# A change to a kernel

A Trainium2 kernel in raw Bass. Each change is traced through the code before it is run; then its result is given, and at the end why.

## The inputs

From the reference program:

~~~python
kernel_name = 'mk_gnn_resnorm_d1_gnn_r8_823984'
_drawn_inputs = setup_inputs
def setup_inputs(seed: int=0):
    np.random.seed(seed)
    _w = jnp.asarray
    def _rec_inputs():
        import jax
        import jax.numpy as jnp
        _gk = jax.random.key(seed)
        x = -0.000202 + 1 * jax.random.normal(jax.random.fold_in(_gk, 1), (6250, 128), jnp.float32)
        src = jax.random.randint(jax.random.fold_in(_gk, 2), (100000,), 0, 6250, jnp.int32)
        dst = jax.random.randint(jax.random.fold_in(_gk, 3), (100000,), 0, 6250, jnp.int32)
        _o = jnp.argsort(dst, stable=True)
        src = src[_o]
        dst = dst[_o]
        edge_attr_128 = -8.16379e-05 + 0.999858 * jax.random.normal(jax.random.fold_in(_gk, 12), (100000, 128), jnp.float32)
        return (x, src, dst, edge_attr_128)
    x, src, dst, edge_attr_128 = _rec_inputs()
    def _L0_gnn_setup():
        import jax, jax.numpy as jnp
        import numpy as np
        N_NODES = 6250
        N_EDGES = 100000
        D = 128
        RRELU_SLOPE = (1.0 / 8.0 + 1.0 / 3.0) / 2.0
        def _layer(h, edge_feats, src, dst, deg, iso, Wn, Ws, Wi, num_nodes):
            msg = (h[src] + edge_feats) @ Wn.T
            agg = jax.ops.segment_sum(msg, dst, num_segments=num_nodes)
            agg = agg / jnp.maximum(deg, 1.0)[:, None]
            self_msg = jnp.where(iso[:, None], h @ Wi.T, h @ Ws.T)
            x = agg + self_msg
            return jnp.where(x >= 0, x, RRELU_SLOPE * x)
        key = jax.random.key(seed)
        ks = jax.random.split(key, 10)
        s = 1.0 / np.sqrt(D)
        return {'node_feats': jax.random.normal(ks[0], (N_NODES, D), dtype=jnp.float32), 'edge_feats': jax.random.normal(ks[1], (N_EDGES, D), dtype=jnp.float32), 'src': jax.random.randint(ks[2], (N_EDGES,), 0, N_NODES, dtype=jnp.int32), 'dst': jax.random.randint(ks[3], (N_EDGES,), 0, N_NODES, dtype=jnp.int32), 'Wn0': jax.random.uniform(ks[4], (D, D), jnp.float32, -s, s), 'Ws0': jax.random.uniform(ks[5], (D, D), jnp.float32, -s, s), 'Wi0': jax.random.uniform(ks[6], (D, D), jnp.float32, -s, s), 'Wn1': jax.random.uniform(ks[7], (D, D), jnp.float32, -s, s), 'Ws1': jax.random.uniform(ks[8], (D, D), jnp.float32, -s, s), 'Wi1': jax.random.uniform(ks[9], (D, D), jnp.float32, -s, s)}
    _L0_gnn_all = _L0_gnn_setup()
    _L0_gnn_in = {k: v for k, v in _L0_gnn_all.items() if k in ('Wn0', 'Ws0', 'Wi0', 'Wn1', 'Ws1', 'Wi1')}
    del _L0_gnn_all
    return {'x': x, 'src': src, 'dst': dst, 'edge_attr_128': edge_attr_128, 'L0_gnn_Wn0': _L0_gnn_in['Wn0'], 'L0_gnn_Ws0': _L0_gnn_in['Ws0'], 'L0_gnn_Wi0': _L0_gnn_in['Wi0'], 'L0_gnn_Wn1': _L0_gnn_in['Wn1'], 'L0_gnn_Ws1': _L0_gnn_in['Ws1'], 'L0_gnn_Wi1': _L0_gnn_in['Wi1']}
def setup_inputs(seed=0):
    import zlib
    import numpy as np
    out = dict(_drawn_inputs(seed))
    spreads = {}
    factors = {}
    for name, (base, spread) in spreads.items():
        noise = np.random.default_rng([zlib.crc32(name.encode()), seed]).standard_normal(out[name].shape)
        drawn = base * np.exp(spread * noise) if base else spread * noise
        out[name] = jnp.asarray(drawn.astype(out[name].dtype))
    for name, factor in factors.items():
        out[name] = (out[name] * factor).astype(out[name].dtype)
    return out
~~~

## The kernel

This version passes the check below. Parts that the changes do not touch are left out, as marked.

~~~python
import concourse.bass as bass
from concourse import mybir
from contextlib import ExitStack
def gnn_resnorm_kernel(nc, x_rows, x_cols, src, dst, edges, wn0, ws0, wi0, wn1, ws1, wi1, out):
    f32, i32, i16 = mybir.dt.float32, mybir.dt.int32, mybir.dt.int16
    bf16, f16 = mybir.dt.bfloat16, mybir.dt.float16
    ALU, ACT, AX = mybir.AluOpType, mybir.ActivationFunctionType, mybir.AxisListType
    EPS = 1e-5
    SLOPE = (1.0 / 8.0 + 1.0 / 3.0) / 2.0
    P = 128
    D = x_rows.shape[1]
    N = out.shape[0]
    SRC_TILES = -(-N // P)
    COLS = x_rows.shape[0]
    TRIO = 3 * P
    TRIOS = COLS // TRIO
    CHUNKS = src.shape[1]
    SUB = 4
    SLOTS = 4
    GC = SUB * SLOTS
    GROUPS = CHUNKS // GC
    STEPS = GROUPS // 3
    SC = 3 * GC
    W = 64
    PAIRS = GC // 2
    WP = 24
    CODES = SRC_TILES * WP
    BANKS = 3
    PIECE = CODES // BANKS
# ... lines 30 to 37 left out
    assert COLS == TRIOS * TRIO and PIECE <= 512 and CHUNKS % GENERAL == 0
    ORDER = [("gather", SUB * j, j) for j in range(SLOTS)]
    for j in range(SLOTS):
        ORDER += [("count", GC + SUB * j, j), ("gather", 2 * GC + SUB * j, j)]
    SW = len(ORDER)
    LAST = ORDER[:SLOTS]
    ALL_WINDOWS = GROUPS * SLOTS
    GATHERED = (2 * STEPS + 1) * SLOTS
    x_parts_rows = nc.dram_tensor("x_parts_rows", (COLS, PARTS * D), bf16, kind="Internal").ap()
    h_parts_rows = nc.dram_tensor("h_parts_rows", (COLS, PARTS * D), bf16, kind="Internal").ap()
    h_cols = nc.dram_tensor("h_cols", (P, COLS), f32, kind="Internal").ap()
    ctx = ExitStack()
    with ctx:
        def sb(name, shape, dt=f32):
            return ctx.enter_context(nc.sbuf_tensor(name, shape, dt))
        def sem(name):
            return ctx.enter_context(nc.semaphore(name))
        EDGE, ROW, DEG = range(3)
        sums = sb("sums", [P, 3, COLS])
        x_stage = sums[:, DEG, 0:SRC_TILES * D].rearrange("p (t d) -> p t d", d=D)
        h_parts = sb("h_parts", [P, SRC_TILES, PARTS, D], bf16)
        counts = sb("counts", [P, PAIRS, CODES], bf16)
        tables = counts[:, :, :].rearrange("p a b -> p (a b)").bitcast(f32)
        TABLES = tables.shape[1] // CHUNKS
        dst_f, dst_raw, scratch_a, scratch_b, first_dst, src_raw = (
            tables[:, i * CHUNKS:(i + 1) * CHUNKS] for i in range(TABLES))
# ... lines 64 to 70 stand in the diff
        pair_i = sb("pair_i", [1, STEPS, PAIRS], i32)
        bad = sb("bad", [P, 1])
        general = sb("general", [1, 1], i32)
        ones = sb("ones", [P, P])
        ones_b = sb("ones_b", [P, P], bf16)
        zeros = sb("zeros", [P, TRIO], bf16)
        column = sb("column", [P, P], bf16)
        codes = sb("codes", [P, CODES], f16)
        ident = sb("ident", [P, P])
        idx = sb("idx", [P, GC], i32)
        rows = sb("rows", [P, GC, PARTS * D], bf16)
        feats = sb("feats", [P, RING * SUB, D])
        feats_rest = sb("feats_rest", [P, RING * SUB, D])
        feats_last = sb("feats_last", [P, RING * SUB, D], bf16)
# ... lines 85 to 97 stand in the diff
        row_parts = sb("row_parts", [P, 3, PARTS, D], bf16)
        turned = sb("turned", [P, TRIO])
        x_trio = turned
# ... lines 101 to 105 left out
        def bank(name, n=1):
            return ctx.enter_context(nc.psum_tensor(name, [P, n, 512], f32))
        ps_win = [bank(f"ps_win{i}") for i in range(2)]
# ... lines 109 to 115 stand in the diff
        iotas_made = sem("iotas_made")
        setup_step = sem("setup_step")
        bases_spread = sem("bases_spread")
        pairs_spread = sem("pairs_spread")
        bad_counted = sem("bad_counted")
        setup_done = sem("setup_done")
# ... lines 122 to 128 left out
        onehot_ready = {kind: sem(f"onehot_{kind}_ready") for kind in ("gather", "count")}
        rows_gathered = [sem(f"rows_gathered{j}") for j in range(SLOTS)]
        feats_loaded = [sem(f"feats_loaded{j}") for j in range(RING)]
        rest_made = sem("rest_made")
# ... lines 133 to 139 stand in the diff
        pair_added = sem("pair_added")
        pool_step = sem("pool_step")
        dve_step = sem("dve_step")
        pe_step = sem("pe_step")
        act_step = sem("act_step")
        rel_ready = sem("rel_ready")
# ... lines 146 to 159 stand in the diff
        last_part_made = sem("last_part_made")
        parts_stored = sem("parts_stored")
        h_turned = sem("h_turned")
        turned_kept = sem("turned_kept")
# ... lines 164 to 178 left out
        def at(v, n=1):
            return bass.ds(v, n)
        def zero(v):
            return isinstance(v, int) and v == 0
# ... lines 183 to 186 left out
        def windows_before(layer, s, general_path=False):
# ... lines 188 to 193 left out
        def _(sp):
# ... lines 195 to 198 left out
            sp.wait_ge(setup_step, 1)
            for r in (0, P + SRC_TILES * P):
                sp.dma_start(x_parts_rows[r:r + P, :], zeros[:, :]).then_inc(x_parts_stored, 16)
            sp.dma_start(src_raw.bitcast(i32), src[:, :]).then_inc(src_loaded, 16)
            for k, w in enumerate((wn0, ws0, wi0, wn1, ws1, wi1)):
                sp.dma_start(wts[:, k, :], w[:, :]).then_inc(wts_loaded, 16)
# ... lines 205 to 212 left out
            def load_feats(chunk, slot, n=SUB):
                sp.dma_start(feats[:, SUB * slot:SUB * slot + n, :],
                             edges[:, at(chunk, n), :]).then_inc(feats_loaded[slot], 16)
            def load_h(layer, u):
# ... lines 217 to 219 left out
                sp.dma_start(h_in[:, :], (x_cols, h_cols)[layer][:, at(u * TRIO, TRIO)]).then_inc(h_loaded, 16)
            def load_x(u):
                if not zero(u):
                    sp.wait_ge(res_made, u)
                sp.dma_start(x_trio[:, :].rearrange("p (t d) -> p t d", d=D),
                             by_tile(x_rows[at(u * TRIO, TRIO), :])).then_inc(x_loaded, 16)
            def step(s):
                for k in range(SW):
                    sp.wait_ge(window_summed, s * SW + k + 1)
# ... lines 229 to 232 left out
            sp.wait_ge(setup_done, 1)
            flag = load_flag(mybir.EngineType.SP)
            with sp.If(flag == 0):
# ... lines 236 to 240 left out
                sp.wait_ge(window_summed, STEPS * SW + 1)
                load_feats(STEPS * SC + LAST[3][1], 3 % RING)
                load_h(0, STEPS)
                sp.wait_ge(parts_stored, 16 * TRIOS)
                sp.wait_ge(turned_stored, 16 * TRIOS)
                sp.wait_ge(group_multiplied, STEPS)
# ... lines 247 to 250 left out
            with sp.Else():
                with sp.Fori(0, ROUNDS) as r:
                    sp.wait_ge(window_summed, r * TRIED + 1)
# ... lines 254 to 258 left out
                sp.wait_ge(turned_stored, 16 * TRIOS)
# ... lines 260 to 265 left out
        def _(pool):
# ... lines 267 to 274 left out
            def gather(table, n, j):
                pool.wait_ge(idx_ready, n + 1)
                pool.sem_inc(pool_step, 1)
# ... lines 278 to 281 left out
            def layers(windows, slots):
                for layer, table in enumerate((x_parts_rows, h_parts_rows)):
                    if layer == 0:
                        pool.wait_ge(x_parts_stored, 16 * (CUTS + 2))
                    else:
                        pool.wait_ge(parts_stored, 16 * TRIOS)
                    pool.sem_inc(pool_step, 1)
# ... lines 289 to 291 left out
            pool.wait_ge(setup_done, 1)
# ... lines 293 to 298 left out
        def _(dve):
            def setup(ins):
                ins.then_inc(setup_step, 1)
                done[0] += 1
                return done[0]
# ... lines 304 to 312 left out
            dve.wait_ge(setup_step, n_dst)
# ... lines 314 to 317 left out
            n_bases = setup(nc.vector.tensor_scalar(pair_f[0:1, :, :], first, float(COLS - P - WP), None, ALU.min))
            dve.wait_ge(setup_step, n_bases)
            setup(nc.vector.tensor_scalar(base_i[0:1, :], base_f[0:1, :], float(P), None, ALU.add))
            setup(nc.vector.tensor_scalar(pair_i[0:1, :, :], pair_f[0:1, :, :], float(P), None, ALU.add))
# ... lines 322 to 333 left out
            nc.vector.memset(sums[:, DEG, :], 0.0).then_inc(degrees_cleared, 1)
            dve.wait_ge(iotas_made, 4)
            setup(nc.vector.tensor_single_scalar(ident[:, :], agg[:, 0:P], 0.0, ALU.is_equal))
            dve.wait_ge(bases_spread, 1)
            dst_w = dst_f.rearrange("p (s c) -> p s c", c=SUB)
            rel_f = scratch_a.rearrange("p (s c) -> p s c", c=SUB)
            setup(nc.vector.tensor_tensor(rel_f, dst_w,
                                          ps_node[:, 0, 0:ALL_WINDOWS].unsqueeze(2).to_broadcast([P, ALL_WINDOWS, SUB]),
                                          ALU.subtract))
# ... lines 343 to 348 stand in the diff
            setup(nc.vector.tensor_tensor(scratch_b, dst_f, first_dst, ALU.is_lt))
            dve.wait_ge(setup_step, n + 1)
            setup(nc.vector.tensor_tensor(first_dst, dst_raw, scratch_b, ALU.max))
            dve.wait_ge(pairs_spread, 1)
            def of_counted(t):
                return t[:, 0:STEPS * SC].rearrange("p (s c) -> p s c", c=SC)[:, :, GC:2 * GC]
# ... lines 355 to 361 stand in the diff
            n = setup(nc.vector.tensor_tensor(rel_p.rearrange("p (q c) -> p q c", c=2),
                                              rel_p.rearrange("p (q c) -> p q c", c=2), pair_base, ALU.subtract))
            dve.wait_ge(setup_step, n)
            out_p = scratch_b[:, 0:STEPS * GC]
            n = setup(nc.vector.tensor_single_scalar(out_p, rel_p, float(WP), ALU.is_ge))
            dve.wait_ge(setup_step, n)
            n = setup(nc.vector.scalar_tensor_tensor(out_p, rel_p, 0.0, out_p, ALU.is_lt, ALU.max))
            dve.wait_ge(setup_step, n)
            n = setup(nc.vector.tensor_tensor(first_dst[:, 0:STEPS * GC], first_dst[:, 0:STEPS * GC], out_p, ALU.max))
            dve.wait_ge(setup_step, n)
            n_bad = setup(nc.vector.reduce_max(bad[:, :], first_dst, AX.X))
            dve.wait_ge(src_loaded, 16)
            src_i = src_raw.bitcast(i32)
            setup(nc.vector.tensor_scalar(src_idx[:, :], src_i, float(P), None, ALU.add))
            part_i = dst_raw.bitcast(i32)
            n = setup(nc.vector.tensor_single_scalar(part_i, src_i, 7, ALU.logical_shift_right))
            dve.wait_ge(setup_step, n)
            n = setup(nc.vector.tensor_copy(scratch_b, part_i))
            dve.wait_ge(setup_step, n)
            setup(nc.vector.tensor_single_scalar(part_i, src_i, P - 1, ALU.bitwise_and))
# ... lines 382 to 391 stand in the diff
            dve.wait_ge(bad_counted, 1)
            nc.vector.tensor_scalar(general[0:1, 0:1], ps_node[0:1, 0, 256:257], 1.0, None, ALU.min).then_inc(setup_done, 1)
            def place_indices(chunk, j):
                nc.vector.tensor_copy(idx[:, SUB * j:SUB * (j + 1)], src_idx[:, at(chunk, SUB)]).then_inc(idx_ready, 1)
            def make_onehot(kind, chunk, j):
                nc.vector.tensor_tensor(onehot[kind][:, SUB * j:SUB * (j + 1), :],
# ... lines 398 to 412 stand in the diff
                nc.vector.tensor_tensor(feats_rest[:, c, :], feats[:, c, :], upper(feats[:, c, :]),
                                        ALU.subtract).then_inc(rest_made, 1)
# ... lines 415 to 417 left out
            def add_window(layer, kind, col, ps):
                if layer:
                    what = slice(ROW, ROW + 1)
                elif kind == "gather":
                    what = slice(EDGE, DEG + 1)
                else:
                    what = slice(EDGE, DEG + 1, 2)
                s = sums[:, what, at(col, W)]
                p = ps[:, 0, 0:3 * W].rearrange("p (k w) -> p k w", w=W)[:, what, :]
                return nc.vector.tensor_tensor(s, s, p, ALU.add)
            def node_inputs(layer, u):
                n = layer * TRIOS + u
                trio = at(u * TRIO, TRIO)
                deg = sums[:, DEG, trio]
                if not zero(n):
                    dve.wait_ge(node_out, n)
# ... lines 434 to 468 stand in the diff
                    dve.wait_ge(last_part_made, u)
                nc.vector.tensor_tensor(h_rest[:, :], h_row[:, :], upper(h_row[:, :]),
                                        ALU.subtract).then_inc(h_rest_made, 1)
                dve.wait_ge(h_rest_made, u + 1)
                if not zero(u):
                    dve.wait_ge(parts_stored, 16 * u)
                nc.vector.tensor_tensor(row_parts[:, :, 2, :], h_rest[:, :].rearrange("p (t d) -> p t d", d=D),
                                        upper(h_rest[:, :]).rearrange("p (t d) -> p t d", d=D),
                                        ALU.subtract).then_inc(last_part_made, 1)
            def statistics(u):
                dve.wait_ge(h_made, TRIOS + u + 1)
                dve.wait_ge(x_loaded, 16 * (u + 1))
                if zero(u):
                    dve.wait_ge(last_part_made, TRIOS)
                else:
                    dve.wait_ge(out_stored, 16 * u)
                nc.vector.tensor_tensor(res[:, :], h_row[:, :], x_trio[:, :], ALU.add).then_inc(res_made, 1)
                dve.wait_ge(res_made, u + 1)
                for t in range(3):
                    nc.vector.bn_stats(stats[:, t, :], res[:, t * D:(t + 1) * D]).then_inc(stats_made, 1)
                dve.wait_ge(stats_made, 3 * (u + 1))
                dve.sem_inc(dve_step, 1)
                for t in range(3):
                    nc.vector.bn_aggr(mv[:, t, :], stats[:, t, :]).then_inc(mv_made, 1)
            def normalize(u):
                dve.wait_ge(std_made, u + 1)
                nc.vector.reciprocal(rstd[:, :], std[:, :]).then_inc(rstd_made, 1)
                dve.wait_ge(rstd_made, u + 1)
                dve.wait_ge(mv_made, 3 * (u + 1))
                for t in range(3):
                    r = res[:, t * D:(t + 1) * D]
                    nc.vector.tensor_scalar(r, r, mv[:, t, 0:1], rstd[:, t:t + 1],
                                            ALU.subtract, ALU.mult).then_inc(y_made, 1)
            def load_columns(table, first, n, most):
                return nc.values_load_multi_w_load_instructions(
                    table[0:1, at(first, n)], (mybir.EngineType.DVE,), min_val=P, max_val=most,
                    skip_runtime_bounds_check_because="the setup keeps the bases within the columns")[1]
            pair_base_of = pair_i[0:1, :, :].rearrange("o s q -> o (s q)")
            def step(layer, s, u=None, last=False):
                if u is not None:
# ... lines 509 to 512 left out
                    dve.wait_ge(pair_added, (layer * STEPS + s) * PAIRS)
                    node_inputs(layer, u)
                ws = order(layer, None if last else s)
                bases = load_columns(base_i, s * 3 * SLOTS, SLOTS if last else 3 * SLOTS, COLS - W)
                before = windows_before(layer, s)
                for k, (kind, chunk, j) in enumerate(ws):
                    n = before + k
                    dve.wait_ge(window_summed, n + 1)
                    if not zero(n):
# ... lines 522 to 528 stand in the diff
                            make_onehot(kind, chunk, j)
                    else:
                        ahead = s * SC + chunk + 2 * GC if chunk < GC else (s + 1) * SC + chunk - 2 * GC
                        place_indices(ahead, j)
                        make_onehot(kind, ahead, j)
                    if layer == 0 and not (last and k >= len(ws) - RING + 1):
                        uses, slot = divmod(k + RING - 1, RING)
                        cut_feats(n + RING - 1, slot, s * (SW // RING) + uses)
# ... lines 537 to 543 stand in the diff
                            cut_h(u)
                        else:
                            statistics(u)
                    if u is not None and k == 1 and layer:
                        normalize(u)
                if not last:
                    g = layer * STEPS + s
                    cols = load_columns(pair_base_of, s * PAIRS, PAIRS, COLS - WP)
                    dve.wait_ge(group_multiplied, g + 1)
                    dve.wait_ge(window_added, before + len(ws))
                    for q in range(PAIRS):
                        r = sums[:, ROW, at(cols[q], WP)]
                        if not (zero(g) and q == 0):
                            dve.wait_ge(pair_added, g * PAIRS + q)
                        nc.vector.tensor_tensor(r, r, ps_dense[:, 0, q * WP:(q + 1) * WP],
                                                ALU.add).then_inc(pair_added, 1)
# ... lines 560 to 567 left out
            def tried_round(layer, r):
                before = (layer * ROUNDS + r) * TRIED
                dve.wait_ge(window_summed, before + 1)
                dve.wait_ge(rel_ready, before + layer * ROUNDS + r + 1)
                nc.vector.tensor_copy(idx[:, 0:GENERAL], src_idx[:, at(r * GENERAL, GENERAL)]).then_inc(idx_ready, 2)
                nc.vector.tensor_scalar(rel_w[:, :], dst_f[:, at(r * GENERAL, GENERAL)], float(P), None,
                                        ALU.add).then_inc(rel_ready, 1)
# ... lines 575 to 577 left out
                with dve.Fori(0, TRIED) as w:
                    n = before + w
                    dve.wait_ge(window_summed, n + 1)
                    dve.wait_ge(rel_ready, n + layer * ROUNDS + r + 2)
                    for k in range(GENERAL):
                        last = nc.vector.tensor_scalar(onehot["gather"][:, k, :], column[:, 0:W], rel_w[:, k:k + 1],
                                                       None, ALU.is_equal)
                    last.then_inc(onehot_ready["gather"], 1)
                    dve.wait_ge(onehot_ready["gather"], n + 1)
                    nc.vector.tensor_scalar(rel_w[:, :], rel_w[:, :], float(W), None,
                                            ALU.subtract).then_inc(rel_ready, 1)
                    dve.wait_ge(window_summed, n + 2)
                    add_window(layer, "gather", w * W, ps_win[0]).then_inc(window_added, 1)
            dve.wait_ge(setup_done, 1)
            flag = load_flag(mybir.EngineType.DVE)
            with dve.If(flag == 0):
# ... lines 594 to 604 stand in the diff
                    step(layer, 0)
                    with dve.Fori(1, STEPS) as s:
                        step(layer, s, u=s - 1)
                    step(layer, STEPS, u=STEPS - 1, last=True)
                    dve.wait_ge(window_added, ALL_WINDOWS + layer * GATHERED)
                    node_trio(layer, TRIOS - 1)
                    if layer == 0:
                        dve.wait_ge(sums_cleared, TRIOS)
            with dve.Else():
                dve.sem_inc(window_summed, 1)
                dve.sem_inc(window_added, 1)
                dve.sem_inc(rel_ready, 1)
                for layer in range(2):
# ... lines 618 to 621 left out
                    with dve.Fori(1, TRIOS) as u:
                        node_trio(layer, u)
                    if layer == 0:
                        dve.wait_ge(sums_cleared, TRIOS)
        @block.scalar
        def _(act):
            for i in range(CUTS):
                t = slice(CUT * i, CUT * (i + 1))
                act.wait_ge(x_staged[i], 16)
                nc.scalar.copy(h_parts[:, t, 0, :], upper(x_stage[:, t, :])).then_inc(x_part[0], 1)
                act.wait_ge(x_rest, i + 1)
                nc.scalar.copy(h_parts[:, t, 1, :], upper(x_stage[:, t, :])).then_inc(x_part[1], 1)
            def keep_counts(layer, s, q):
                g = layer * STEPS + s
                for b in range(BANKS):
                    act.wait_ge(piece_counted, (g * PAIRS + q) * BANKS + b + 1)
                    if q == 0 and b == 0 and not zero(g):
# ... lines 639 to 650 stand in the diff
                    act.wait_ge(parts_stored, 16 * u)
                nc.scalar.copy(row_parts[:, :, 0, :],
                               upper(h_row[:, :]).rearrange("p (t d) -> p t d", d=D)).then_inc(part_copied, 1)
                act.wait_ge(h_rest_made, u + 1)
                nc.scalar.copy(row_parts[:, :, 1, :],
                               upper(h_rest[:, :]).rearrange("p (t d) -> p t d", d=D)).then_inc(part_copied, 1)
                act.wait_ge(part_copied, 2 * (u + 1))
                act.wait_ge(last_part_made, u + 1)
                act.dma_start(by_tile(h_parts_rows[at(u * TRIO, TRIO), :]),
                              row_parts[:, :, :, :].rearrange("p t k d -> p t (k d)")).then_inc(parts_stored, 16)
            def keep_turned(u):
# ... lines 662 to 668 stand in the diff
                act.wait_ge(mv_made, 3 * (u + 1))
                nc.scalar.activation(std[:, :], mv[:, :, 1], ACT.Sqrt, bias=eps[:, :]).then_inc(std_made, 1)
            def store(u, first=0, full=3, tail=0):
                act.wait_ge(y_made, 3 * (u + 1))
                act.dma_start(by_tile(out[at(u * TRIO - P + first * P, (full - first) * P), :]),
                              res[:, first * D:full * D].rearrange("p (t d) -> p t d", d=D)).then_inc(out_stored, 16)
                if tail:
                    act.dma_start(out[N - tail:N, :], res[0:tail, full * D:(full + 1) * D]).then_inc(out_stored, 16)
            def store_any(u):
                if zero(u):
                    store(u, first=1)
                elif isinstance(u, int) and u == TRIOS - 1:
                    store(u, full=1, tail=N % P)
# ... lines 682 to 693 stand in the diff
                        else:
                            root(u)
                    if q == 5:
                        if layer == 0:
# ... lines 698 to 705 stand in the diff
                else:
                    root(u)
                    store_any(u)
# ... lines 709 to 714 stand in the diff
                    with act.Fori(2, STEPS) as s:
                        step(layer, s, s - 1)
                    node_trio(layer, STEPS - 1)
                    node_trio(layer, TRIOS - 1)
            with act.Else():
                for layer in range(2):
                    node_trio(layer, 0)
                    with act.Fori(1, TRIOS - 1) as u:
                        node_trio(layer, u)
                    node_trio(layer, TRIOS - 1)
            act.wait_ge(out_stored, 16 * (TRIOS + 1))
        @block.tensor
        def _(pe):
# ... lines 728 to 734 stand in the diff
            nc.tensor.matmul(ps_node[0:1, 0, 256:257], bad[:, :], ones[:, 0:1],
                             start=True, stop=True).then_inc(bad_counted, 1)
            def sum_window(layer, kind, ps, slot, feats_slot, n=SUB):
                r0, f0 = SUB * slot, SUB * feats_slot
                parts = {
                    EDGE: lambda k: [upper(feats[:, f0 + k, :]), upper(feats_rest[:, f0 + k, :]), feats_last[:, f0 + k, :]],
                    ROW: lambda k: [rows[:, r0 + k, i * D:(i + 1) * D] for i in range(PARTS)],
                    DEG: lambda k: [ones_b[:, :]],
                }
                for what, cut in parts.items():
                    if (layer and what != ROW) or (kind == "count" and what == ROW):
                        continue
                    lefts = [(left, k) for k in range(n) for left in cut(k)]
                    for i, (left, k) in enumerate(lefts):
                        last = nc.tensor.matmul(ps[:, 0, what * W:(what + 1) * W], left, onehot[kind][:, r0 + k, :],
                                                start=(i == 0), stop=(i == len(lefts) - 1))
# ... lines 751 to 757 stand in the diff
                    for c in range(2):
                        last = nc.tensor.matmul(ps_count[:, b, 0:PIECE], is_lane[:, q % 2, c, :],
                                                is_code[:, q % 2, c, b * PIECE:(b + 1) * PIECE],
                                                start=(c == 0), stop=(c == 1))
                    last.then_inc(piece_counted, 1)
            def multiply(layer, s, i):
                g = layer * STEPS + s
                if i == 0:
                    pe.wait_ge(piece_kept, (g + 1) * PAIRS * BANKS)
                    if not zero(g):
                        pe.wait_ge(pair_added, g * PAIRS)
                    if layer:
                        pe.wait_ge(parts_loaded, 16 * CUTS)
                for t in range(CUT * i, CUT * (i + 1)):
                    for k in range(PARTS):
                        last = nc.tensor.matmul(ps_dense[:, 0, 0:PAIRS * WP], h_parts[:, t, k, :],
                                                counts[:, :, t * WP:(t + 1) * WP],
                                                start=(t == 0 and k == 0), stop=(t == SRC_TILES - 1 and k == PARTS - 1))
                if i == CUTS - 1:
# ... lines 777 to 798 stand in the diff
                pieces = list(range(CUTS))
                for k, (kind, chunk, j) in enumerate(order(layer, None if last else s)):
                    n = before + k
                    nth = 2 * SLOTS * s + j + (0 if chunk < GC else SLOTS)
                    if kind == "gather":
                        pe.wait_ge(onehot_ready[kind], layer * GATHERED + nth + 1)
                        uses = layer * GATHERED // SLOTS + 2 * s + (0 if chunk < GC else 1)
                        pe.wait_ge(rows_gathered[j], 16 * SUB * (uses + 1))
                    else:
                        pe.wait_ge(onehot_ready[kind], s * SLOTS + j + 1)
                    if layer == 0:
                        pe.wait_ge(feats_cut, n + 1)
                    if not (isinstance(n, int) and n < 2):
                        pe.wait_ge(window_added, n - 1)
                    sum_window(layer, kind, ps_win[k % 2], j, k % RING).then_inc(window_summed, 1)
                    if last:
# ... lines 815 to 819 left out
                    if chunk < GC:
                        count_pair(layer, s, 2 * k)
                        count_pair(layer, s, 2 * k + 1)
                        if k == 0 and u is not None:
# ... lines 824 to 829 left out
            def tried_round(layer, r):
                for j in range(2):
                    if layer == 0:
                        pe.wait_ge(feats_cut, r * 2 + j + 1)
                    pe.wait_ge(rows_gathered[j], 16 * SUB * (layer * ROUNDS + r + 1))
                pe.sem_inc(pe_step, 1)
                with pe.Fori(0, TRIED) as w:
                    n = (layer * ROUNDS + r) * TRIED + w
                    pe.wait_ge(onehot_ready["gather"], n + 1)
                    pe.wait_ge(window_added, n + 1)
                    sum_window(layer, "gather", ps_win[0], 0, 0, n=GENERAL).then_inc(window_summed, 1)
            pe.wait_ge(setup_done, 1)
# ... lines 842 to 871 left out
    P, GROUP = 128, 2048
    n, e = x.shape[0], src.shape[0]
    before, after, e_pad = P, -(n + P) % (3 * P), -e % GROUP
# ... lines 875 to 882 left out
    for layer in range(2):
        for kind in "nsi":
# ... lines 885 to 895 left out
~~~

## The check

Each version is built for the chip and then run in the instruction-level simulator with its race detector on. The run must end, and the outputs must be finite and agree with the reference within bounds. A version can fail by a data race, a semaphore race, a deadlock, NaN or inf, wrong values, a read of memory that it has not written, or a refusal by the build. The simulator fills memory that was never written with NaN and refuses most reads of bytes that still belong to an earlier tile.

## Change 1, to the kernel above

~~~diff
--- before.py
+++ after.py
@@ -64,7 +64,8 @@
         src_idx = sb("src_idx", [P, CHUNKS], i16)
         rel = sb("rel", [P, (STEPS + 1) * SC], bf16)
         code = sb("code", [P, STEPS + 1, GC])
-        lane_of = sb("lane_of", [P, STEPS + 1, GC])
+        less_lane = sb("less_lane", [P, STEPS + 1, GC])
+        less_rel = sb("less_rel", [P, STEPS + 1, GC])
         base_f = sb("base_f", [1, ALL_WINDOWS])
         base_i = sb("base_i", [1, ALL_WINDOWS], i32)
         pair_f = sb("pair_f", [1, STEPS, PAIRS])
@@ -85,13 +86,18 @@
         onehot = {kind: sb(f"onehot_{kind}", [P, GC, W], bf16) for kind in ("gather", "count")}
         is_code = sb("is_code", [P, 2, 2, CODES], bf16)
         is_lane = sb("is_lane", [P, 2, 2, P], bf16)
+        lane_squares = sb("lane_squares", [P, 2 * P], bf16)
+        rel_squares = sb("rel_squares", [P, SUB * W], bf16)
         rel_w = sb("rel_w", [P, GENERAL])
         wts = sb("wts", [P, 6, D])
         agg = sb("agg", [P, TRIO])
-        degree = sb("degree", [P, TRIO])
+        deg_row = sb("deg_row", [1, TRIO])
+        deg_inv = sb("deg_inv", [P, TRIOS, 3])
+        inv_now = sb("inv_now", [P, 3])
         h_in = sb("h_in", [P, TRIO])
         h_con = sb("h_con", [P, TRIO])
-        leaked = sb("leaked", [P, TRIO])
+        mean = sb("mean", [P, TRIO])
+        total = sb("total", [P, TRIO])
         h_row = sb("h_row", [P, TRIO])
         h_rest = sb("h_rest", [P, TRIO])
         res = h_rest
@@ -109,7 +115,7 @@
         ps_count = bank("ps_count", BANKS)
         ps_dense = bank("ps_dense")
         ps_node = bank("ps_node")
-        ps_turn = bank("ps_turn")
+        ps_self = bank("ps_self")
         dst_loaded = sem("dst_loaded")
         src_loaded = sem("src_loaded")
         wts_loaded = sem("wts_loaded")
@@ -133,7 +139,10 @@
         feats_cut = sem("feats_cut")
         window_summed = sem("window_summed")
         window_added = sem("window_added")
-        pair_ready = sem("pair_ready")
+        codes_ready = sem("codes_ready")
+        lanes_squared = sem("lanes_squared")
+        lanes_ready = sem("lanes_ready")
+        rel_squared = sem("rel_squared")
         piece_counted = sem("piece_counted")
         piece_kept = sem("piece_kept")
         group_multiplied = sem("group_multiplied")
@@ -146,14 +155,16 @@
         h_loaded = sem("h_loaded")
         agg_summed = sem("agg_summed")
         con_made = sem("con_made")
+        deg_taken = sem("deg_taken")
+        deg_turned = sem("deg_turned")
         deg_clamped = sem("deg_clamped")
         deg_inverted = sem("deg_inverted")
-        factor_made = sem("factor_made")
+        mean_made = sem("mean_made")
+        total_made = sem("total_made")
         h_split = sem("h_split")
         node_in = sem("node_in")
         sums_cleared = sem("sums_cleared")
         node_out = sem("node_out")
-        leak_made = sem("leak_made")
         h_made = sem("h_made")
         part_copied = sem("part_copied")
         h_rest_made = sem("h_rest_made")
@@ -343,6 +354,11 @@
             n = setup(nc.vector.tensor_single_scalar(scratch_b, dst_f, float(N), ALU.is_lt))
             dve.wait_ge(setup_step, n)
             setup(nc.vector.tensor_copy(rel[:, 0:CHUNKS], scratch_a))
+            n = setup(nc.vector.tensor_scalar(less_rel[:, 0:STEPS, :],
+                                              scratch_a[:, 0:STEPS * SC].rearrange("p (s c) -> p s c", c=SC)[:, :, GC:2 * GC],
+                                              -1.0, None, ALU.mult))
+            dve.wait_ge(setup_step, n)
+            setup(nc.vector.tensor_copy(less_rel[:, STEPS, :], less_rel[:, 0, :]))
             n = setup(nc.vector.scalar_tensor_tensor(dst_raw, scratch_a, float(W), scratch_b, ALU.is_ge, ALU.mult))
             dve.wait_ge(setup_step, n)
             n = setup(nc.vector.scalar_tensor_tensor(dst_raw, scratch_a, 0.0, dst_raw, ALU.is_lt, ALU.max))
@@ -355,7 +371,7 @@
             def pairs(t):
                 return t.rearrange("p s (q c) -> p s q c", c=2)
             PW = STEPS * PAIRS
-            pair_base = ps_turn[:, 0, 0:PW].unsqueeze(2).to_broadcast([P, PW, 2])
+            pair_base = ps_self[:, 0, 0:PW].unsqueeze(2).to_broadcast([P, PW, 2])
             rel_p = scratch_a[:, 0:STEPS * GC]
             n = setup(nc.vector.tensor_copy(rel_p.rearrange("p (s c) -> p s c", c=GC), of_counted(dst_f)))
             dve.wait_ge(setup_step, n)
@@ -382,10 +398,10 @@
             n = setup(nc.vector.scalar_tensor_tensor(code[:, 0:STEPS, :], of_counted(scratch_b), float(WP),
                                                      rel_p.rearrange("p (s c) -> p s c", c=GC), ALU.mult, ALU.add))
             dve.wait_ge(setup_step, n)
-            n = setup(nc.vector.tensor_copy(lane_of[:, 0:STEPS, :], of_counted(part_i)))
+            n = setup(nc.vector.tensor_scalar(less_lane[:, 0:STEPS, :], of_counted(part_i), -1.0, None, ALU.mult))
             dve.wait_ge(setup_step, n)
             setup(nc.vector.tensor_copy(code[:, STEPS, :], code[:, 0, :]))
-            n = setup(nc.vector.tensor_copy(lane_of[:, STEPS, :], lane_of[:, 0, :]))
+            n = setup(nc.vector.tensor_copy(less_lane[:, STEPS, :], less_lane[:, 0, :]))
             dve.wait_ge(setup_step, n)
             setup_marks["bases"], setup_marks["bad"] = n_bases, n_bad
             dve.wait_ge(degrees_cleared, 1)
@@ -398,15 +414,13 @@
                                         column[:, 0:W].unsqueeze(1).to_broadcast([P, SUB, W]),
                                         rel[:, at(chunk, SUB)].unsqueeze(2).to_broadcast([P, SUB, W]),
                                         ALU.is_equal).then_inc(onehot_ready[kind], 1)
-            def make_pair(n, s, q):
+            def make_codes(n, s, q):
                 if not (isinstance(n, int) and n < 2):
                     dve.wait_ge(piece_counted, (n - 1) * BANKS)
                 for c in range(2):
-                    nc.vector.tensor_scalar(is_code[:, q % 2, c, :], codes[:, :], code[:, at(s), 2 * q + c],
-                                            None, ALU.is_equal)
-                    last = nc.vector.tensor_scalar(is_lane[:, q % 2, c, :], column[:, :], lane_of[:, at(s), 2 * q + c],
+                    last = nc.vector.tensor_scalar(is_code[:, q % 2, c, :], codes[:, :], code[:, at(s), 2 * q + c],
                                                    None, ALU.is_equal)
-                last.then_inc(pair_ready, 1)
+                last.then_inc(codes_ready, 1)
             def cut_feats(n, slot, uses):
                 c = slice(SUB * slot, SUB * (slot + 1))
                 dve.wait_ge(feats_loaded[slot], 16 * (uses + 1))
@@ -434,35 +448,40 @@
                 nc.vector.tensor_tensor(agg[:, :], sums[:, EDGE, trio], sums[:, ROW, trio],
                                         ALU.add).then_inc(agg_summed, 1)
                 nc.vector.tensor_single_scalar(h_con[:, :], deg, 0.0, ALU.is_gt).then_inc(con_made, 1)
-                if layer == 0:
-                    nc.vector.tensor_scalar_max(degree[:, :], deg, 1.0).then_inc(deg_clamped, 1)
-                    dve.wait_ge(deg_clamped, n + 1)
-                    nc.vector.reciprocal(degree[:, :], degree[:, :]).then_inc(deg_inverted, 1)
-                    dve.wait_ge(deg_inverted, n + 1)
-                    dve.wait_ge(con_made, n + 1)
-                    nc.vector.tensor_tensor(deg, degree[:, :], h_con[:, :], ALU.mult).then_inc(factor_made, 1)
                 dve.wait_ge(con_made, n + 1)
                 dve.wait_ge(h_loaded, 16 * (n + 1))
                 nc.vector.tensor_tensor(h_con[:, :], h_in[:, :], h_con[:, :], ALU.mult).then_inc(h_split, 1)
-                dve.wait_ge(agg_summed, n + 1)
-                if layer == 0:
-                    dve.wait_ge(factor_made, n + 1)
-                nc.vector.tensor_tensor(agg[:, :], agg[:, :], deg, ALU.mult).then_inc(node_in, 1)
                 dve.wait_ge(h_split, n + 1)
                 nc.vector.tensor_tensor(h_in[:, :], h_in[:, :], h_con[:, :], ALU.subtract).then_inc(node_in, 1)
-                if layer == 0:
-                    nc.vector.tensor_tensor(sums[:, ROW, trio], zeros[:, :], zeros[:, :],
-                                            ALU.add).then_inc(sums_cleared, 1)
+            def invert(layer, u):
+                n = layer * TRIOS + u
+                if not zero(n):
+                    dve.wait_ge(mean_made, 3 * n)
+                if layer:
+                    nc.vector.tensor_copy(inv_now[:, :], deg_inv[:, at(u), :]).then_inc(deg_inverted, 1)
+                    return
+                dve.wait_ge(deg_turned, u + 1)
+                nc.vector.tensor_scalar_max(inv_now[:, :], ps_node[:, 0, TRIO:TRIO + 3], 1.0).then_inc(deg_clamped, 1)
+                dve.wait_ge(deg_clamped, u + 1)
+                nc.vector.reciprocal(inv_now[:, :], inv_now[:, :]).then_inc(deg_inverted, 1)
+                dve.wait_ge(deg_inverted, u + 1)
+                nc.vector.tensor_tensor(deg_inv[:, at(u), :], inv_now[:, :], zeros[:, 0:3], ALU.add)
             def activate(layer, u):
                 n = layer * TRIOS + u
+                invert(layer, u)
+                if not zero(n):
+                    dve.wait_ge(h_made, n)
+                dve.wait_ge(mean_made, 3 * (n + 1))
+                nc.vector.tensor_tensor(total[:, :], ps_self[:, 0, 0:TRIO], mean[:, :], ALU.add).then_inc(total_made, 1)
                 if layer == 0 and not zero(u):
                     dve.wait_ge(part_copied, 2 * u)
                     dve.wait_ge(h_turned, u)
                 elif layer and zero(u):
                     dve.wait_ge(part_copied, 2 * TRIOS)
                     dve.wait_ge(h_turned, TRIOS)
-                dve.wait_ge(leak_made, n + 1)
-                nc.vector.tensor_tensor(h_row[:, :], ps_node[:, 0, 0:TRIO], leaked[:, :], ALU.max).then_inc(h_made, 1)
+                dve.wait_ge(total_made, n + 1)
+                nc.vector.scalar_tensor_tensor(h_row[:, :], total[:, :], SLOPE, total[:, :],
+                                               ALU.mult, ALU.max).then_inc(h_made, 1)
             def cut_h(u):
                 dve.wait_ge(h_made, u + 1)
                 if not zero(u):
@@ -522,7 +541,7 @@
                         dve.wait_ge(window_added, n)
                     add_window(layer, kind, bases[chunk // SUB], ps_win[k % 2]).then_inc(window_added, 1)
                     if kind == "count":
-                        make_onehot(kind, (s + 1) * SC + chunk, j)
+                        pass
                     elif last:
                         if layer == 0:
                             place_indices(chunk, j)
@@ -537,7 +556,7 @@
                     if chunk < GC and not last:
                         for q in (2 * k + 2, 2 * k + 3):
                             m = (layer * STEPS + s) * PAIRS + q
-                            make_pair(m, s + q // PAIRS, q % PAIRS)
+                            make_codes(m, s + q // PAIRS, q % PAIRS)
                     if u is not None and k == 0:
                         activate(layer, u)
                         if layer == 0:
@@ -594,11 +613,8 @@
                 for kind, chunk, j in LAST:
                     place_indices(chunk, j)
                     make_onehot(kind, chunk, j)
-                for kind, chunk, j in ORDER:
-                    if kind == "count":
-                        make_onehot(kind, chunk, j)
                 for q in range(2):
-                    make_pair(q, 0, q)
+                    make_codes(q, 0, q)
                 for k in range(RING - 1):
                     cut_feats(k, k, 0)
                 for layer in range(2):
@@ -639,12 +655,46 @@
                         act.wait_ge(group_multiplied, g)
                     nc.scalar.copy(counts[:, q, b * PIECE:(b + 1) * PIECE],
                                    ps_count[:, b, 0:PIECE]).then_inc(piece_kept, 1)
-            def leak(layer, u):
+            def make_lanes(n, s, q):
+                if not zero(n):
+                    act.wait_ge(lanes_ready, n)
+                act.wait_ge(setup_done, 1)
+                act.sem_inc(act_step, 1)
+                for c in range(2):
+                    nc.scalar.activation(lane_squares[:, c * P:(c + 1) * P], column[:, :], ACT.Square,
+                                         bias=less_lane[:, at(s), 2 * q + c]).then_inc(lanes_squared, 1)
+                act.wait_ge(lanes_squared, 2 * (n + 1))
+                nc.scalar.activation(is_lane[:, q % 2, :, :].rearrange("p c l -> p (c l)"), lane_squares[:, :], ACT.Relu,
+                                     bias=ones[:, 0:1], scale=-2.0).then_inc(lanes_ready, 1)
+            def make_onehot(n, s, j):
+                if not (isinstance(n, int) and n < SLOTS):
+                    act.wait_ge(window_summed, (s - 1) * SW + SLOTS + 2 * j + 1)
+                if not zero(n):
+                    act.wait_ge(onehot_ready["count"], n)
+                act.sem_inc(act_step, 1)
+                for c in range(SUB):
+                    nc.scalar.activation(rel_squares[:, c * W:(c + 1) * W], column[:, 0:W], ACT.Square,
+                                         bias=less_rel[:, at(s), SUB * j + c]).then_inc(rel_squared, 1)
+                act.wait_ge(rel_squared, SUB * (n + 1))
+                nc.scalar.activation(onehot["count"][:, SUB * j:SUB * (j + 1), :].rearrange("p c w -> p (c w)"),
+                                     rel_squares[:, :], ACT.Relu, bias=ones[:, 0:1], scale=-2.0
+                                     ).then_inc(onehot_ready["count"], 1)
+            def take_degree(u):
+                if not zero(u):
+                    act.wait_ge(deg_turned, u)
+                act.wait_ge(agg_summed, u + 1)
+                act.sem_inc(act_step, 1)
+                nc.scalar.copy(deg_row[0:1, :], sums[0:1, DEG, at(u * TRIO, TRIO)]).then_inc(deg_taken, 1)
+                nc.scalar.copy(sums[:, ROW, at(u * TRIO, TRIO)], zeros[:, :]).then_inc(sums_cleared, 1)
+            def scale(layer, u):
                 n = layer * TRIOS + u
                 act.wait_ge(node_out, n + 1)
+                act.wait_ge(deg_inverted, n + 1)
                 if not zero(n):
-                    act.wait_ge(h_made, n)
-                nc.scalar.mul(leaked[:, :], ps_node[:, 0, 0:TRIO], SLOPE).then_inc(leak_made, 1)
+                    act.wait_ge(total_made, n)
+                for t in range(3):
+                    nc.scalar.activation(mean[:, t * D:(t + 1) * D], ps_node[:, 0, t * D:(t + 1) * D], ACT.Copy,
+                                         scale=inv_now[:, t:t + 1]).then_inc(mean_made, 1)
             def keep_h(u):
                 act.wait_ge(h_made, u + 1)
                 if not zero(u):
@@ -662,7 +712,7 @@
                 act.wait_ge(h_turned, u + 1)
                 if not zero(u):
                     act.wait_ge(turned_stored, 16 * u)
-                nc.scalar.copy(turned[:, :], ps_turn[:, 0, 0:TRIO]).then_inc(turned_kept, 1)
+                nc.scalar.copy(turned[:, :], ps_node[:, 0, 0:TRIO]).then_inc(turned_kept, 1)
                 act.wait_ge(turned_kept, u + 1)
                 act.dma_start(h_cols[:, at(u * TRIO, TRIO)], turned[:, :]).then_inc(turned_stored, 16)
             def root(u):
@@ -682,12 +732,15 @@
                 else:
                     store(u)
             def step(layer, s, u=None):
+                if u is not None and layer == 0:
+                    take_degree(u)
                 for q in range(PAIRS):
                     keep_counts(layer, s, q)
+                    make_lanes((layer * STEPS + s) * PAIRS + q + 2, s + (q + 2) // PAIRS, (q + 2) % PAIRS)
                     if u is None:
                         continue
                     if q == 1:
-                        leak(layer, u)
+                        scale(layer, u)
                     if q == 3:
                         if layer == 0:
                             keep_h(u)
@@ -698,8 +751,13 @@
                             keep_turned(u)
                         else:
                             store_any(u)
+                if layer == 0:
+                    for j in range(SLOTS):
+                        make_onehot((s + 1) * SLOTS + j, s + 1, j)
             def node_trio(layer, u):
-                leak(layer, u)
+                if layer == 0:
+                    take_degree(u)
+                scale(layer, u)
                 if layer == 0:
                     keep_h(u)
                     keep_turned(u)
@@ -709,6 +767,10 @@
             act.wait_ge(setup_done, 1)
             flag = load_flag(mybir.EngineType.Activation)
             with act.If(flag == 0):
+                for q in range(2):
+                    make_lanes(q, 0, q)
+                for j in range(SLOTS):
+                    make_onehot(j, 0, j)
                 for layer in range(2):
                     step(layer, 0)
                     step(layer, 1, 0)
@@ -728,7 +790,7 @@
             pe.wait_ge(setup_step, setup_marks["bases"])
             nc.tensor.matmul(ps_node[:, 0, 0:ALL_WINDOWS], ones[0:1, :], base_f[0:1, :],
                              start=True, stop=True).then_inc(bases_spread, 1)
-            nc.tensor.matmul(ps_turn[:, 0, 0:STEPS * PAIRS], ones[0:1, :],
+            nc.tensor.matmul(ps_self[:, 0, 0:STEPS * PAIRS], ones[0:1, :],
                              pair_f[0:1, :, :].rearrange("o s q -> o (s q)"),
                              start=True, stop=True).then_inc(pairs_spread, 1)
             pe.wait_ge(setup_step, setup_marks["bad"])
@@ -751,7 +813,8 @@
                 return last
             def count_pair(layer, s, q):
                 n = (layer * STEPS + s) * PAIRS + q
-                pe.wait_ge(pair_ready, n + 1)
+                pe.wait_ge(codes_ready, n + 1)
+                pe.wait_ge(lanes_ready, n + 1)
                 for b in range(BANKS):
                     if not zero(n):
                         pe.wait_ge(piece_kept, (n - 1) * BANKS + b + 1)
@@ -777,22 +840,30 @@
                     last.then_inc(group_multiplied, 1)
             def node_products(layer, u):
                 n = layer * TRIOS + u
-                pe.wait_ge(node_in, 2 * (n + 1))
                 if zero(n):
                     pe.wait_ge(wts_loaded, 16 * 6)
                 else:
                     pe.wait_ge(h_made, n)
+                    pe.wait_ge(turned_kept, u if layer == 0 else TRIOS)
+                if layer == 0:
+                    pe.wait_ge(deg_taken, u + 1)
+                    for t in range(3):
+                        last = nc.tensor.matmul(ps_node[:, 0, TRIO + t:TRIO + t + 1], deg_row[0:1, t * P:(t + 1) * P],
+                                                ones[0:1, 0:1], start=True, stop=True)
+                    last.then_inc(deg_turned, 1)
+                pe.wait_ge(node_in, n + 1)
                 for t in range(3):
-                    for k, left in enumerate((agg, h_con, h_in)):
-                        last = nc.tensor.matmul(ps_node[:, 0, t * D:(t + 1) * D], left[:, t * P:(t + 1) * P],
-                                                wts[:, 3 * layer + k, :], start=(k == 0), stop=(k == 2))
+                    for k, left in ((0, agg), (1, h_con), (2, h_in)):
+                        last = nc.tensor.matmul((ps_self if k else ps_node)[:, 0, t * D:(t + 1) * D],
+                                                left[:, t * P:(t + 1) * P], wts[:, 3 * layer + k, :],
+                                                start=(k != 2), stop=(k != 1))
                 last.then_inc(node_out, 1)
             def turn(u):
                 pe.wait_ge(h_made, u + 1)
                 if not zero(u):
                     pe.wait_ge(turned_kept, u)
                 for t in range(3):
-                    last = nc.tensor.transpose(ps_turn[:, 0, t * P:(t + 1) * P], h_row[:, t * D:(t + 1) * D], ident[:, :])
+                    last = nc.tensor.transpose(ps_node[:, 0, t * P:(t + 1) * P], h_row[:, t * D:(t + 1) * D], ident[:, :])
                 last.then_inc(h_turned, 1)
             def step(layer, s, u=None, last=False):
                 before = windows_before(layer, s)
~~~

### Trace

1. The hunks, in order.
 - `lane_of` becomes `less_lane`; `less_rel` is added ([P,17,16] f32).
 - `lane_squares`, `rel_squares`, `deg_row`, `deg_inv`, `inv_now`, `mean` and `total` are added; `degree` and `leaked` are removed.
 - Bank `ps_turn` becomes `ps_self`.
 - Semaphores: `codes_ready`, `lanes_squared`, `lanes_ready`, `rel_squared`, `deg_taken`, `deg_turned`, `mean_made` and `total_made` are added; `pair_ready`, `factor_made` and `leak_made` are removed.
 - Setup fills `less_rel` and `less_lane` and reads the pair bases from `ps_self`.
 - DVE `make_pair` becomes `make_codes`; `node_inputs` shrinks; `invert` is new; `activate` works through `total`. Count one-hots leave DVE.
 - ACT gains `make_lanes`, `make_onehot`, `take_degree` and `scale`; `keep_turned` reads `ps_node`.
 - PE: `count_pair` waits twice; `node_products` turns degrees into `ps_node` columns 384 to 386 and splits its products over two banks; `turn` writes `ps_node`.

2. Sizes. N=6250 gives SRC_TILES=49, COLS=6528 and TRIOS=17. CHUNKS=784 (49 groups of 16), STEPS=16, SW=12, PAIRS=8, CODES=1176. Is there space? RING is not printed; `load_feats(STEPS * SC + LAST[3][1], 3 % RING)` after one further window suggests 3. In bytes: sums 78336, h_parts 37632, counts 18816 make 134784. The index and setup tables through `general` bring 143848; constants, ident and idx 148568; rows 160856; feats and parts 176216; one-hots and codes 190744; the two squares 191768; rel_w (about 32) and wts 194872; agg, deg_row, deg_inv, inv_now 198160; six trios 207376; row_parts and turned 211216. The Trainium skill's SBUF page gives about 208 KiB usable, 212992 bytes. About 1.7 KB remains for the small statistics buffers in the omitted lines 101 to 105. PSUM is 2+3+1+1+1 = 8 banks. It appears to fit.

3. Are the one-hot values exact? `Square(column - lane)` is 0 or at least 1, and bf16 rounding keeps it so; `Relu(1 - 2*sq)` is 1 or 0. `less_rel[s, 4j+c]` is chunk 48s+16+4j+c, the chunk that the count one-hot used before. Row 16 copies row 0 and is written before `setup_done`. Values close.

4. Is `is_lane` rewritten while PE reads it? `make_lanes` for pair n+2 follows `keep_counts` of pair n, which waits `piece_counted` up to 3(n+1), so PE has left that slot. The scratch is guarded by `act.wait_ge(lanes_ready, n)`. Layer 1's last trip makes pairs 256 and 257, reading row 16: in bounds and unused.

5. Count one-hots: the first four are made before the loops. At the end of step 0 the wait for j=0 is `window_summed` at 0+4+0+1=5, the count window k=4; at j=3 it is 11. At s=15 the waits are 185 to 191, all reached. PE needs `s * SLOTS + j + 1`, at most 64 for s=15; ACT has produced 64 by the end of step 14. No cycle: ACT's keeps for a step precede these waits, and PE's count windows need no later ACT work of that step.

6. Does the degree chain deadlock? DVE `node_inputs` increments `agg_summed`; ACT `take_degree` follows; PE waits `deg_taken` and increments `deg_turned`; DVE `invert` gives `deg_inverted`; ACT `scale` waits that and `node_out`; DVE waits `mean_made`. Each link uses work already issued earlier in its engine's order. ACT reaches `scale` at q=1, needing count pairs 0 and 1. The exact PE placement of `node_products` is in omitted lines, though `if k == 0 and u is not None:` shows it after those pairs. Closed on what is printed.

7. `sums_cleared`: ACT clears ROW after `agg_summed`. At u=0 the trio covers nodes up to 255, while step 1's edges start near node 384 for about 16 edges a node; so DVE's concurrent adds are on other columns. 17 calls match `dve.wait_ge(sums_cleared, TRIOS)`.

8. `node_in` now rises once per trio and PE waits `n + 1`; agg is an earlier DVE write, and DVE is strict FIFO. For accumulation, `start=(k != 2), stop=(k != 1)` gives agg True/True in `ps_node`, h_con True/False and h_in False/True in `ps_self`: two sound groups. Each later `start` clears bits only, after the earlier group is whole.

9. `deg_inv[:, at(u), :]` has shape [P,1,3] against `inv_now` [P,3]; both hold three elements per partition. No printed line shows whether the builder objects, so nothing rests on it. The write has no increment, but a later DVE instruction increments `total_made`, and DVE waits for it before layer 1 reads.

10. Who touches the `ps_node` bank at the same time? In layer 0 PE runs three degree matmuls into columns 384 to 386; the third does `last.then_inc(deg_turned, 1)`. PE then does `pe.wait_ge(node_in, n + 1)` and writes columns 0 to 383 of the same 2 KiB bank. DVE does `dve.wait_ge(deg_turned, u + 1)` and reads `ps_node[:, 0, TRIO:TRIO + 3]`.

11. Does something make PE wait for that read? `node_in` is incremented in `node_inputs`, which DVE's `step` runs before the window loop; `activate` with `invert` runs at k=0, later. For u=0: `node_in` is already 1, PE passes its wait straight after the degree matmuls, and DVE's read is released by the same matmuls. `node_products` waits only `wts_loaded`, `deg_taken` and `node_in` for u=0; for a middle u=8, also `h_made` 8 and `turned_kept` 8, both from trio 7. None follows the read of the current trio. Conversely, DVE waits `deg_turned`, not `node_out`.

12. Do disjoint columns save it? The Trainium skill's PSUM page states that a TensorE write and a VectorE read in one bank and quadrant collide even at disjoint columns, and that guarding must be by bank. Both accesses cover all four quadrants. So steps 10 and 11 leave an unordered bank conflict in every layer-0 trio. Byte for byte the data would be right, so a detector that compares only bytes would stay silent.

13. The other `ps_node` uses: ACT `scale` waits `node_out` and `deg_inverted`, after both PE and the DVE read. `turn` waits `h_made`, which follows `mean_made`. The next trio waits `turned_kept`. `ps_self` is read after `mean_made`, hence after `node_out`. These are ordered by bank.

14. Weighing: arithmetic, counters, slots and space close on the printed lines. The remaining fault is the DVE read of columns 384 to 386 against PE's agg products in the same bank, first met at layer 0, trio 0. It is expected as a bank conflict under the race detector; the shape question in step 9 and the detector's granularity leave doubt.

Verdict before the run: it fails with a data race (chance of passing: 42 in 100).

### Result

The version failed with a data race.

~~~text
PsumBankConflict: PSUM bank conflict (core 0): DVE READ(ps_node) and the earlier PE WRITE(ps_node) both use PSUM bank 6, partitions 0-31, and nothing orders them: the earlier instruction is PE instruction #536 and engine DVE is only synchronized with PE instructions through #529.
Prior Instruction I-5371 :  PE Matmult out=[dt.float32@ps_node_set+256:[[512, 128], [1, 128]]] in=[dt.float32@wts_set:[[768, 128], [1, 128]], dt.float32@agg_set+256:[[384, 128], [1, 128]]] start_tensor_calc=True stop_tensor_calc=True tile_size=(128, 128) tile_position=(0, 0) 
Current Instruction I-1167 : DVE TensorScalarPtr wait:S[deg_turned]>=R[DVE_DVE___fori_1018_i_snap_1021] out=[dt.float32@inv_now_set:[[3, 128], [1, 3]]] in=[dt.float32@ps_node_set+384:[[512, 128], [1, 3]], 1] op0=AluOpType.max reverse0=False op1=AluOpType.bypass reverse1=False apply_transpose=False is_tensor_scalar_addr=False is_scalar_tensor_tensor=False is_tensor_tensor_scan=False negate_second_output=False  update:S[deg_clamped]++1
~~~

## Trying a fix

Steps 10 to 12 found it. PE #529 fits the last degree matmul, which `deg_turned` covers. #536 is the `agg` product for t=2, at `ps_node` +256. I-1167 reads +384. PE's products must wait for `deg_clamped`, the completion of that read.

~~~diff
--- before.py
+++ after.py
@@ -852,4 +852,5 @@
                                                 ones[0:1, 0:1], start=True, stop=True)
                     last.then_inc(deg_turned, 1)
+                    pe.wait_ge(deg_clamped, u + 1)
                 pe.wait_ge(node_in, n + 1)
                 for t in range(3):
~~~

`deg_clamped` rises once per layer-0 trio, on completion of the only read of columns 384 to 386, so `u + 1` orders every later `ps_node` write. DVE reaches that read after window 0 and pairs 0 and 1, which PE issues before `node_products`, so no cycle shows on the printed lines. The placement inside the left-out PE lines and a fault later than trio 0 remain the risks; both look smaller than the cure. Chance of passing: 83 in 100.

The patched version passed the check.

The pass confirms that waiting for `deg_clamped` clears the conflict and closes no cycle; it does not test a chip, as the patched version was not run on one. The patch cures the fault and keeps the whole change. It gives up the overlap of the read with the `ps_self` products, which use another bank; those could be issued first, with the wait before the `agg` products. The forecast's order of `node_products` after pairs 0 and 1 rests on left-out lines.

## Why change 1 failed

The rule is in the message and the Trainium skill's PSUM page: two engines on one bank and quadrant collide even at disjoint columns, so the order has to cover the bank. Before the change DVE's read of `ps_node` in `activate` waited for `leak_made`, which follows `node_out`, so PE's products were complete by then. A run on a chip can go wrong: the page reports an error and wrong data for readers when the two overlap.

The trace in hindsight. The forecast was right, and steps 10 to 12 decided it.

Step 11 overstates one link. "`node_in` is already 1" does not follow, because `deg_taken` waits only for `agg_summed`, and `node_in` comes later, after `h_loaded`. The conflict stands, since DVE still issues that increment before its read. The step's "also" for u=8 is loose too: PE waits for `wts_loaded` only when `n` is zero, and this does not touch the conflict.

Step 2's totals recount, but rest on a guessed RING and rel_w size. Step 6 rests partly on left-out PE lines. The result settles step 12's doubt: the detector goes by bank. The patched version's pass settles for the check the space in step 2, the links of step 6 and the shapes in step 9, whose lines it keeps. No second fault showed.

To carry over. When a small PE result is placed in spare columns of a bank that PE goes on to write, check that PE's next write there waits for the other engine's read. Semaphores must order the PSUM accesses of two different engines by bank and quadrant, even where the columns are disjoint.
